# A change to a kernel

A Trainium2 kernel in Tile. Each change is traced through the code before it is run; then its result is given, and at the end why.

## The inputs

From the reference program:

~~~python
kernel_name = 'mk_decoder_preln_d1_seqx_r8_2adb53'
~~~

The reference program's inputs, by name, type and shape:

~~~text
x: float32 [32, 64, 512]
ctx_4096: float32 [32, 64, 512]
pos_BxS2: int32 [32, 64]
mask_BxSxS2_ik0: int32 [32, 64, 64]
L0_attn_in_proj_w: float32 [512, 2048]
L0_attn_conv_w: float32 [1024, 4]
L0_attn_conv_b: float32 [1024]
L0_attn_x_proj_w: float32 [64, 1024]
L0_attn_dt_proj_w: float32 [1024, 32]
L0_attn_dt_bias: float32 [1024]
L0_attn_A_log: float32 [1024, 16]
L0_attn_D_param: float32 [1024]
L0_attn_out_proj_w: float32 [512, 1024]
L0_attn_dt_ln_w: float32 [32]
L0_attn_B_ln_w: float32 [16]
L0_attn_C_ln_w: float32 [16]
L0_xattn_Wq: float32 [512, 4096]
L0_xattn_Wk: float32 [512, 1024]
L0_xattn_Wv: float32 [512, 1024]
L0_xattn_Wo: float32 [4096, 512]
L0_ffn_A_w: float32 [512, 512]
L0_ffn_B_w: float32 [512, 512]
L0_ffn_Wq_w: float32 [16, 512]
L0_ffn_keys: float32 [64, 16]
~~~

## The kernel

This version passes the check below.

~~~python
import math
from contextlib import ExitStack
import concourse.bass as bass
import concourse.tile as tile
from concourse import mybir
from concourse.masks import make_identity
from concourse._compat import with_exitstack
F32 = mybir.dt.float32
F32R = mybir.dt.float32r
I32 = mybir.dt.int32
AF = mybir.ActivationFunctionType
ALU = mybir.AluOpType
AX = mybir.AxisListType
PSUM = bass.MemoryType.PSUM
DRAM = bass.MemoryType.DRAM
P = 128
NB = 32
S = 64
D = 512
T = NB * S
DIN = 1024
NST = 16
DTR = 32
KT = D // P
CH = DIN // P
HEADS = 32
KVH = 8
HD = 128
NEXP = 64
RANK = 8
LOGSET = "natural_log_exp_and_others"
GM = 256
NBM = GM // S
NTM = GM // P
NBLK = GM // 32
GA = 512
NBA = GA // S
NTA = GA // P
@with_exitstack
def decoder_kernel(
    ctx: ExitStack,
    tc: tile.TileContext,
    x,
    ctxT,
    pos,
    mask,
    w_in,
    conv_w,
    conv_b,
    w_x,
    w_dt,
    a_log,
    d_par,
    w_out,
    ln_w,
    w_q,
    w_k,
    w_v,
    w_o,
    f_a,
    f_b,
    f_r,
    f_k,
    rope_tab,
    out,
):
    nc = tc.nc
    PE, DVE, ACT, POOL, SP = nc.tensor, nc.vector, nc.scalar, nc.gpsimd, nc.sync
    dram = ctx.enter_context(tc.tile_pool(name="dram", bufs=1, space=DRAM))
    x1_d = dram.tile([T, D], F32, name="x1_d")
    const = ctx.enter_context(tc.tile_pool(name="const", bufs=1))
    ident = const.tile([P, P], F32, name="ident")
    make_identity(nc, ident)
    ACT.preload_act_table_set(LOGSET)
    def rsqrt_newton(pool, ms, n, tag):
        lg = pool.tile([P, n], F32, tag=tag + "_lg", name=tag + "_lg")
        ACT.activation(lg, ms, AF.Ln)
        r0 = pool.tile([P, n], F32, tag=tag + "_r0", name=tag + "_r0")
        ACT.activation(r0, lg, AF.Exp, scale=-0.5)
        t = pool.tile([P, n], F32, tag=tag + "_t", name=tag + "_t")
        DVE.tensor_tensor(t, r0, r0, ALU.mult)
        DVE.tensor_tensor(t, t, ms, ALU.mult)
        DVE.tensor_scalar(t, t, -0.5, 1.5, ALU.mult, ALU.add)
        r = pool.tile([P, n], F32, tag=tag + "_r", name=tag + "_r")
        DVE.tensor_tensor(r, r0, t, ALU.mult)
        return r
    def layernorm(pool, xts, tag):
        n = len(xts)
        mv = pool.tile([P, n, 2], F32, tag=tag + "_mv", name=tag + "_mv")
        for j, xt in enumerate(xts):
            st = pool.tile([P, 6], F32, tag=tag + "_st", name=tag + "_st")
            DVE.bn_stats(st, xt)
            DVE.bn_aggr(mv[:, j, :], st)
        var = pool.tile([P, n], F32, tag=tag + "_var", name=tag + "_var")
        DVE.tensor_scalar(var, mv[:, :, 1], 1e-5, None, ALU.add)
        rstd = rsqrt_newton(pool, var, n, tag)
        return mv, rstd
    def mamba():
        with ExitStack() as mctx:
            wp = mctx.enter_context(tc.tile_pool(name="m_w", bufs=1))
            p1 = mctx.enter_context(tc.tile_pool(name="m_p1", bufs=1))
            p2 = mctx.enter_context(tc.tile_pool(name="m_p2", bufs=2))
            ep = mctx.enter_context(tc.tile_pool(name="m_e", bufs=4))
            ps_s = mctx.enter_context(tc.tile_pool(name="m_ps_s", bufs=2, space=PSUM))
            ps_m = mctx.enter_context(tc.tile_pool(name="m_ps_m", bufs=2, space=PSUM))
            ps_t = mctx.enter_context(tc.tile_pool(name="m_ps_t", bufs=2, space=PSUM))
            nw = DTR + 2 * NST
            wx = wp.tile([P, CH, nw], F32, name="wx")
            SP.dma_start(wx, w_x)
            wdt = wp.tile([DTR + 1, DIN], F32, name="wdt")
            SP.dma_start(wdt, w_dt)
            cw = wp.tile([P, CH, 4], F32, name="cw")
            SP.dma_start(cw, conv_w)
            cb = wp.tile([P, CH], F32, name="cb")
            SP.dma_start(cb, conv_b)
            dp = wp.tile([P, CH], F32, name="dp")
            SP.dma_start(dp, d_par)
            lnw = wp.tile([P, nw], F32, name="lnw")
            SP.dma_start(lnw, ln_w.unsqueeze(0).broadcast_to([P, nw]))
            alog = wp.tile([P, CH * NST], F32, name="alog")
            SP.dma_start(alog, a_log)
            a_neg = wp.tile([P, CH * NST], F32, name="a_neg")
            ACT.activation(a_neg, alog, AF.Exp)
            DVE.tensor_scalar(a_neg, a_neg, -1.0, None, ALU.mult)
            identr = wp.tile([P, P], F32R, name="identr")
            ACT.activation(identr, ident, AF.Copy)
            sel = wp.tile([P, 4, 4, 32], F32, name="sel")
            for q in range(4):
                for i in range(4):
                    POOL.tensor_scalar(
                        sel[:, q, i, :], ident[:, q * 32 : (q + 1) * 32], 1.0, None, ALU.mult
                    )
            delta = wp.tile([P, 32], F32, name="delta")
            DVE.tensor_tensor(delta, ident[:, 0:32], ident[:, 32:64], ALU.add)
            DVE.tensor_tensor(delta, delta, ident[:, 64:96], ALU.add)
            DVE.tensor_tensor(delta, delta, ident[:, 96:128], ALU.add)
            dtrT2 = []
            for i in range(2):
                t = wp.tile([DTR + 1, GM], F32, name=f"dtrT{i}")
                POOL.memset(t[DTR : DTR + 1, :], 1.0)
                dtrT2.append(t)
            class G:
                pass
            def front(g):
                v = G()
                r0 = g * GM
                xts = []
                for j in range(NTM):
                    xt = p1.tile([P, D], F32, tag=f"xt{j}", name="xt", bufs=1)
                    SP.dma_start(xt, x[r0 + j * P : r0 + (j + 1) * P, :])
                    xts.append(xt)
                mv, rstd = layernorm(p2, xts, "mln")
                xnT = p2.tile([P, KT, GM], F32, tag="xnT", name="xnT", bufs=2)
                for j in range(NTM):
                    xn = p2.tile([P, D], F32, tag="ab", name="xn", bufs=1)
                    DVE.tensor_scalar(
                        xn, xts[j], mv[:, j, 0:1], rstd[:, j : j + 1], ALU.subtract, ALU.mult
                    )
                    pt = ps_t.tile([P, KT, P], F32, tag="pt", name="pt")
                    for k in range(KT):
                        PE.transpose(pt[:, k, :], xn[:, k * P : (k + 1) * P], ident)
                    ACT.activation(xnT[:, :, j * P : (j + 1) * P], pt, AF.Copy)
                yield v
                xz = p2.tile([P, 2 * CH, GM], F32, tag="xz", name="xz", bufs=2)
                v.xc = xz[:, 0:CH, :]
                v.zs = xz[:, CH : 2 * CH, :]
                for c2 in range(CH):
                    pm = ps_m.tile([P, 2, NBM, S], F32, tag="pm", name="pm")
                    for h in range(2):
                        c = 2 * c2 + h
                        wi = p2.tile([P, KT, P], F32, tag="wi", name="wi", bufs=4)
                        SP.dma_start(wi, w_in[c])
                        for k in range(KT):
                            PE.matmul(
                                pm[:, h, :, :],
                                wi[:, k, :],
                                xnT[:, k, :],
                                start=(k == 0),
                                stop=(k == KT - 1),
                            )
                    if c2 >= CH // 2:
                        DVE.tensor_copy(
                            xz[:, 2 * c2 : 2 * c2 + 2, :].rearrange("p h t -> p (h t)"),
                            pm.rearrange("p h b t -> p (h b t)"),
                        )
                        if c2 % 2 == 1:
                            yield v
                        continue
                    for h in range(2):
                        c = 2 * c2 + h
                        acc = xz[:, c, :].rearrange("p (b t) -> p b t", t=S)
                        ACT.activation(
                            acc,
                            pm[:, h, :, :],
                            AF.Identity,
                            bias=cb[:, c : c + 1],
                            scale=cw[:, c, 3:4],
                        )
                        for k in range(3):
                            sh = 3 - k
                            DVE.scalar_tensor_tensor(
                                acc[:, :, sh:],
                                pm[:, h, :, : S - sh],
                                cw[:, c, k : k + 1],
                                acc[:, :, sh:],
                                ALU.mult,
                                ALU.add,
                            )
                    if c2 % 2 == 1:
                        yield v
                ACT.activation(xz, xz, AF.Silu)
                tc.keep_in_program_order(ACT.preload_act_table_set(LOGSET))
                pp = ps_t.tile([P, NTM, nw], F32, tag="pt", name="pp")
                for j in range(NTM):
                    for c in range(CH):
                        PE.matmul(
                            pp[:, j, :],
                            xz[:, c, j * P : (j + 1) * P],
                            wx[:, c, :],
                            start=(c == 0),
                            stop=(c == CH - 1),
                        )
                ssm = p2.tile([P, NTM, nw], F32, tag="ssm", name="ssm")
                ACT.activation(ssm, pp, AF.Copy)
                sq = p2.tile([P, NTM, nw], F32, tag="sq", name="sq", bufs=1)
                DVE.tensor_tensor(sq, ssm, ssm, ALU.mult)
                ms = p2.tile([P, 3, NTM], F32, tag="ms", name="ms")
                segs = [(0, DTR), (DTR, NST), (DTR + NST, NST)]
                for i, (o, n) in enumerate(segs):
                    DVE.tensor_reduce(ms[:, i, :], sq[:, :, o : o + n], AX.X, ALU.add)
                    DVE.tensor_scalar(ms[:, i, :], ms[:, i, :], 1.0 / n, 1e-6, ALU.mult, ALU.add)
                rs = rsqrt_newton(p2, ms.rearrange("p a b -> p (a b)"), 3 * NTM, "mrs")
                rsv = rs.rearrange("p (a b) -> p a b", a=3)
                for i, (o, n) in enumerate(segs):
                    DVE.tensor_tensor(
                        ssm[:, :, o : o + n],
                        ssm[:, :, o : o + n],
                        rsv[:, i, :].unsqueeze(2).broadcast_to([P, NTM, n]),
                        ALU.mult,
                    )
                DVE.tensor_tensor(
                    ssm, ssm, lnw.unsqueeze(1).broadcast_to([P, NTM, nw]), ALU.mult
                )
                v.dtrT = dtrT2[g % 2]
                pd = ps_t.tile([DTR, NTM, P], F32, tag="pt", name="pd")
                for j in range(NTM):
                    PE.transpose(pd[:, j, :], ssm[:, j, 0:DTR], ident)
                DVE.tensor_copy(v.dtrT[0:DTR, :], pd.rearrange("p a b -> p (a b)"))
                pc = ps_t.tile([NST, NTM, P], F32, tag="pt", name="pc")
                for j in range(NTM):
                    PE.transpose(pc[:, j, :], ssm[:, j, DTR + NST : nw], ident)
                cT = p2.tile([NST, GM], F32, tag="cT", name="cT", bufs=1)
                DVE.tensor_copy(cT, pc.rearrange("p a b -> p (a b)"))
                c_d = dram.tile([NBM, NST, S], F32, tag="c_d", name="c_d", bufs=2)
                SP.dma_start(
                    c_d.rearrange("b n t -> n b t"), cT.rearrange("n (b t) -> n b t", t=S)
                )
                v.crep = []
                for b in range(NBM):
                    cr = p2.tile([P, NST, S], F32, tag="crep", name="crep", bufs=7)
                    SP.dma_start(cr, c_d[b].unsqueeze(0).broadcast_to([P, NST, S]))
                    v.crep.append(cr)
                pb = ps_t.tile([P, NTM, 4, NST], F32, tag="pt", name="pb")
                for j in range(NTM):
                    for q in range(4):
                        PE.matmul(
                            pb[:, j, q, :],
                            sel[:, q].rearrange("p a b -> p (a b)"),
                            ssm[:, j, DTR : DTR + NST],
                            start=True,
                            stop=True,
                        )
                bst = p2.tile([P, NBLK, NST], F32R, tag="bst", name="bst")
                pbv = pb.rearrange("p j q n -> p (j q) n")
                ACT.activation(bst, pbv, AF.Copy)
                DVE.tensor_tensor(
                    bst[64:128], pbv[64:128], bst[64:128].bitcast(F32), ALU.subtract
                )
                v.dgs = []
                for bk in range(NBLK):
                    dg = p2.tile([P, NST, 32], F32R, tag="dg", name="dg", bufs=12)
                    DVE.tensor_tensor(
                        dg,
                        bst[:, bk, :].bitcast(F32).unsqueeze(2).broadcast_to([P, NST, 32]),
                        delta.unsqueeze(1).broadcast_to([P, NST, 32]),
                        ALU.mult,
                    )
                    v.dgs.append(dg)
                yield v
            def scan(g, v, c2):
                pdt = ps_m.tile([P, 2, GM], F32, tag="pm", name="pdt")
                for h in range(2):
                    c = 2 * c2 + h
                    PE.matmul(
                        pdt[:, h, :],
                        wdt[:, c * P : (c + 1) * P],
                        v.dtrT,
                        start=True,
                        stop=True,
                    )
                ab = p2.tile([P, 2, GM], F32, tag="ab", name="ab", bufs=1)
                ACT.activation(ab, pdt, AF.Abs)
                ACT.activation(ab, ab, AF.Exp, scale=-1.0)
                w1 = p2.tile([P, 2, GM], F32, tag="w1", name="w1", bufs=1)
                DVE.tensor_scalar(w1, ab, 1.0, None, ALU.add)
                lg = p2.tile([P, 2, GM], F32, tag="lg", name="lg", bufs=1)
                ACT.activation(lg, w1, AF.Ln)
                DVE.scalar_tensor_tensor(ab, w1, -1.0, ab, ALU.add, ALU.subtract)
                DVE.tensor_tensor(lg, lg, ab, ALU.subtract)
                dt = p2.tile([P, 2, GM], F32, tag="dt", name="dt")
                DVE.scalar_tensor_tensor(dt, pdt, 0.0, lg, ALU.max, ALU.add)
                dtx = p2.tile([P, 2, GM], F32, tag="w1", name="dtx", bufs=1)
                DVE.tensor_tensor(dtx, dt, v.xc[:, 2 * c2 : 2 * c2 + 2, :], ALU.mult)
                hl = p2.tile([P, 2 * NBLK, 2, 2, 32], F32R, tag="hl", name="hl", bufs=1)
                dtxv = (
                    dtx.rearrange("p h (b t) -> p (h b) t", t=32)
                    .unsqueeze(2)
                    .broadcast_to([P, 2 * NBLK, 2, 32])
                )
                ACT.activation(hl[:, :, :, 0, :], dtxv, AF.Copy)
                DVE.tensor_tensor(
                    hl[:, :, :, 1, :], dtxv, hl[:, :, :, 0, :].bitcast(F32), ALU.subtract
                )
                for h in range(2):
                    c = 2 * c2 + h
                    st = p2.tile([P, NBLK, P], F32R, tag="st", name="st", bufs=2)
                    for b4 in range(NBLK // 4):
                        pst = ps_t.tile([P, 4, P], F32R, tag="pt", name="pst")
                        for i in range(4):
                            src = hl[:, h * NBLK + b4 * 4 + i]
                            PE.transpose(
                                pst[:, i, :], src.rearrange("p a b t -> p (a b t)"), identr
                            )
                        if b4 == 0:
                            ACT.activation(
                                st[:, b4 * 4 : b4 * 4 + 4, :], pst.bitcast(F32), AF.Copy
                            )
                        else:
                            DVE.tensor_copy(st[:, b4 * 4 : b4 * 4 + 4, :], pst.bitcast(F32))
                    es = []
                    for o in range(2):
                        e = ep.tile([P, NBM, 8, S], F32, tag="e", name="e")
                        POOL.memset(e[:, :, :, 0:1], 0.0)
                        for n in range(8):
                            ci = c * NST + o * 8 + n
                            ACT.activation(
                                e[:, :, n, 1:],
                                dt[:, h, :].rearrange("p (b t) -> p b t", t=S)[:, :, 1:],
                                AF.Exp,
                                scale=a_neg[:, ci : ci + 1],
                            )
                        for b2 in range(NBM // 2):
                            pss = ps_s.tile([P, 2, 8, S], F32, tag="pss", name="pss")
                            for bb in range(2):
                                for u in range(2):
                                    bk = 4 * b2 + 2 * bb + u
                                    PE.matmul(
                                        pss[:, bb, :, u * 32 : u * 32 + 32],
                                        st[:, bk, :],
                                        v.dgs[bk][:, o * 8 : o * 8 + 8, :],
                                        start=True,
                                        stop=True,
                                    )
                            ev = e[:, 2 * b2 : 2 * b2 + 2].rearrange("p b n t -> p (b n t)")
                            DVE.tensor_tensor_scan(
                                ev,
                                ev,
                                pss.rearrange("p b n t -> p (b n t)"),
                                0.0,
                                ALU.mult,
                                ALU.add,
                            )
                        for b in range(NBM):
                            POOL.tensor_tensor(
                                e[:, b], e[:, b], v.crep[b][:, o * 8 : o * 8 + 8, :], ALU.mult
                            )
                        es.append(e)
                    POOL.dma_start(
                        out=es[0].rearrange("p b n t -> p (b n t)"),
                        in_=es[1].rearrange("p b n t -> p (b n t)"),
                        accum_op=ALU.add,
                    )
                    ys = p2.tile([P, NBM, S], F32, tag="ys", name="ys")
                    DVE.tensor_reduce(ys, es[0].rearrange("p b n t -> p b t n"), AX.X, ALU.add)
                    ysf = ys.rearrange("p b t -> p (b t)")
                    DVE.scalar_tensor_tensor(
                        ysf, v.xc[:, c, :], dp[:, c : c + 1], ysf, ALU.mult, ALU.add
                    )
                    yt = p2.tile([P, GM], F32, tag="yt", name="yt", bufs=12)
                    DVE.tensor_tensor(yt, ysf, v.zs[:, c, :], ALU.mult)
                    v.yt.append(yt)
            def back(g, v):
                r0 = g * GM
                pos_ = [ps_m.tile([P, D], F32, tag="pm", name="po") for _ in range(NTM)]
                for c in range(CH):
                    wo = p2.tile([P, D], F32, tag="wo", name="wo", bufs=4)
                    SP.dma_start(wo, w_out[c])
                    for j in range(NTM):
                        PE.matmul(
                            pos_[j],
                            v.yt[c][:, j * P : (j + 1) * P],
                            wo,
                            start=(c == 0),
                            stop=(c == CH - 1),
                        )
                for j in range(NTM):
                    xr = p2.tile([P, D], F32, tag="xr", name="xr", bufs=2)
                    SP.dma_start(xr, x[r0 + j * P : r0 + (j + 1) * P, :])
                    DVE.tensor_tensor(xr, pos_[j], xr, ALU.add)
                    SP.dma_start(x1_d[r0 + j * P : r0 + (j + 1) * P, :], xr)
            ng = T // GM
            cur = None
            for v in front(0):
                cur = v
            for g in range(ng):
                cur.yt = []
                gen = front(g + 1) if g + 1 < ng else iter(())
                nxt = None
                for c2 in range(CH // 2):
                    scan(g, cur, c2)
                    nxt = next(gen, nxt)
                    if c2 == CH // 2 - 1:
                        for nxt in gen:
                            pass
                back(g, cur)
                cur = nxt
    def attention():
        with ExitStack() as actx:
            wp = actx.enter_context(tc.tile_pool(name="a_w", bufs=1))
            p1 = actx.enter_context(tc.tile_pool(name="a_p1", bufs=1))
            p2 = actx.enter_context(tc.tile_pool(name="a_p2", bufs=2))
            p3 = actx.enter_context(tc.tile_pool(name="a_p3", bufs=3))
            ps_q = actx.enter_context(tc.tile_pool(name="a_ps_q", bufs=2, space=PSUM))
            ps_s = actx.enter_context(tc.tile_pool(name="a_ps_s", bufs=2, space=PSUM))
            ps_t = actx.enter_context(tc.tile_pool(name="a_ps_t", bufs=1, space=PSUM))
            ps_v = actx.enter_context(tc.tile_pool(name="a_ps_v", bufs=2, space=PSUM))
            ps_o = actx.enter_context(tc.tile_pool(name="a_ps_o", bufs=1, space=PSUM))
            fa = wp.tile([P, KT, D], F32, name="fa")
            SP.dma_start(fa, f_a)
            fb = wp.tile([P, KT, D], F32, name="fb")
            SP.dma_start(fb, f_b)
            fr = wp.tile([P, KT, NST], F32, name="fr")
            SP.dma_start(fr, f_r)
            fk = wp.tile([NST, NEXP], F32, name="fk")
            SP.dma_start(fk, f_k)
            neg = wp.tile([P, 1], F32, name="neg")
            DVE.memset(neg, -1e9 * math.sqrt(HD))
            SCALE = 1.0 / math.sqrt(HD)
            def split(pool, src, shape, tag, bufs, lo_engine, psum_src=False):
                hi = pool.tile(shape, F32R, tag=tag + "h", name=tag + "h", bufs=bufs)
                lo = pool.tile(shape, F32R, tag=tag + "l", name=tag + "l", bufs=bufs)
                ACT.activation(hi, src, AF.Copy)
                lo_engine.tensor_tensor(lo, src, hi.bitcast(F32), ALU.subtract)
                return hi, lo
            def load_split(src, shape, tag, bufs):
                stg = p2.tile(shape, F32, tag="stg", name="stg", bufs=2)
                SP.dma_start(stg, src)
                return split(p2, stg, shape, tag, bufs, POOL)
            for g in range(T // GA):
                r0 = g * GA
                b0 = g * NBA
                accs = []
                for j in range(NTA):
                    a = p1.tile([P, D], F32, tag=f"acc{j}", name="acc")
                    SP.dma_start(a, x1_d[r0 + j * P : r0 + (j + 1) * P, :])
                    accs.append(a)
                mv, rstd = layernorm(p2, accs, "aln")
                xh = p1.tile([P, KT, GA], F32R, tag="xh", name="xh")
                xl = p1.tile([P, KT, GA], F32R, tag="xl", name="xl")
                ch = p1.tile([P, KT, GA], F32R, tag="ch", name="ch")
                cl = p1.tile([P, KT, GA], F32R, tag="cl", name="cl")
                for j in range(NTA):
                    xn = p2.tile([P, D], F32, tag="t1", name="xn", bufs=2)
                    DVE.tensor_scalar(
                        xn, accs[j], mv[:, j, 0:1], rstd[:, j : j + 1], ALU.subtract, ALU.mult
                    )
                    pt = ps_t.tile([P, KT, P], F32, tag="pt", name="pt")
                    for k in range(KT):
                        PE.transpose(pt[:, k, :], xn[:, k * P : (k + 1) * P], ident)
                    js = slice(j * P, (j + 1) * P)
                    ACT.activation(xh[:, :, js], pt, AF.Copy)
                    DVE.tensor_tensor(xl[:, :, js], pt, xh[:, :, js].bitcast(F32), ALU.subtract)
                    stg = p2.tile([P, KT, P], F32, tag="stg", name="stgc", bufs=2)
                    SP.dma_start(
                        stg,
                        ctxT[:, r0 + j * P : r0 + (j + 1) * P].rearrange("(k p) t -> p k t", p=P),
                    )
                    ACT.activation(ch[:, :, js], stg, AF.Copy)
                    POOL.tensor_tensor(cl[:, :, js], stg, ch[:, :, js].bitcast(F32), ALU.subtract)
                cosT = p1.tile([P, GA], F32, tag="cosT", name="cosT")
                sinT = p1.tile([P, GA], F32, tag="sinT", name="sinT")
                for j in range(NTA):
                    pi = p2.tile([P, 1], I32, tag="pi", name="pi")
                    SP.dma_start(pi, pos[r0 + j * P : r0 + (j + 1) * P].unsqueeze(1))
                    cs = p2.tile([P, 2 * HD], F32, tag="cs", name="cs")
                    POOL.indirect_dma_start(
                        out=cs,
                        out_offset=None,
                        in_=rope_tab,
                        in_offset=bass.IndirectOffsetOnAxis(ap=pi[:, 0:1], axis=0),
                    )
                    pt = ps_t.tile([P, KT, P], F32, tag="pt", name="pcs")
                    for i in range(2):
                        PE.transpose(pt[:, i, :], cs[:, i * HD : (i + 1) * HD], ident)
                    ACT.activation(cosT[:, j * P : (j + 1) * P], pt[:, 0, :], AF.Copy)
                    ACT.activation(sinT[:, j * P : (j + 1) * P], pt[:, 1, :], AF.Copy)
                mk = p1.tile([P, NBA, S], I32, tag="mk", name="mk")
                for h in range(2):
                    SP.dma_start(mk[64 * h : 64 * h + 64], mask[:, b0 : b0 + NBA, :])
                mz = p1.tile([P, NBA, S], I32, tag="mz", name="mz")
                DVE.tensor_scalar(mz, mk, 0, None, ALU.is_equal)
                def mm3(o, lh, ll, rh, rl, first, last):
                    PE.matmul(o, lh, rh, start=first, stop=False)
                    PE.matmul(o, lh, rl, start=False, stop=False)
                    PE.matmul(o, ll, rh, start=False, stop=last)
                def rope(pq, outs):
                    t1 = p2.tile([P, GA], F32, tag="t1", name="t1", bufs=2)
                    DVE.tensor_tensor(t1, pq, cosT, ALU.mult)
                    qs = p2.tile([P, GA], F32, tag="qs", name="qs", bufs=2)
                    ACT.activation(qs[0:64], pq[64:128], AF.Copy)
                    ACT.activation(qs[64:128], pq[0:64], AF.Copy)
                    POOL.tensor_tensor(qs, qs, sinT, ALU.mult)
                    n = GA // len(outs)
                    for i, o in enumerate(outs):
                        POOL.tensor_tensor(
                            o,
                            t1[:, i * n : (i + 1) * n].rearrange("p (b t) -> p b t", t=S),
                            qs[:, i * n : (i + 1) * n].rearrange("p (b t) -> p b t", t=S),
                            ALU.add,
                        )
                vt = None
                for kv in range(KVH):
                    if kv % 2 == 0:
                        vh, vl = load_split(w_v[kv // 2, :, 0:2, :], [P, 2, 2 * HD], "wv0", 1)
                        vh2, vl2 = load_split(w_v[kv // 2, :, 2:4, :], [P, 2, 2 * HD], "wv1", 1)
                        vt = p2.tile([P, NTA, 2 * HD], F32, tag="vt", name="vt")
                        for j2 in range(NTA // 2):
                            pv = ps_q.tile([P, 2, 2 * HD], F32, tag="pq", name="pv")
                            for jj in range(2):
                                js = slice((2 * j2 + jj) * P, (2 * j2 + jj + 1) * P)
                                for k in range(KT):
                                    wh, wl = (vh, vl) if k < 2 else (vh2, vl2)
                                    mm3(
                                        pv[:, jj, :],
                                        ch[:, k, js],
                                        cl[:, k, js],
                                        wh[:, k % 2, :],
                                        wl[:, k % 2, :],
                                        k == 0,
                                        k == KT - 1,
                                    )
                            ACT.activation(vt[:, 2 * j2 : 2 * j2 + 2, :], pv, AF.Copy)
                    vo = (kv % 2) * HD
                    kh, kl = load_split(w_k[kv], [P, KT, HD], "wq", 3)
                    pk = ps_q.tile([P, GA], F32, tag="pq", name="pk")
                    for k in range(KT):
                        mm3(pk, kh[:, k, :], kl[:, k, :], ch[:, k, :], cl[:, k, :], k == 0, k == KT - 1)
                    kT = p2.tile([P, NBA, S], F32, tag="kT", name="kT")
                    rope(pk, [kT])
                    qTs = [
                        p2.tile([P, 4, 4, S], F32, tag="qT", name="qT", bufs=3)
                        for _ in range(NBA // 4)
                    ]
                    wos = []
                    for h in range(4):
                        qh, ql = load_split(w_q[kv * 4 + h], [P, KT, HD], "wq", 3)
                        pq = ps_q.tile([P, GA], F32, tag="pq", name="pq")
                        for k in range(KT):
                            mm3(pq, qh[:, k, :], ql[:, k, :], xh[:, k, :], xl[:, k, :], k == 0, k == KT - 1)
                        rope(pq, [q[:, :, h, :] for q in qTs])
                    for h in range(4):
                        wos.append(load_split(w_o[kv * 4 + h], [P, D], "wo", 5))
                    for u in range(NBA // 4):
                        qT = qTs[u]
                        pS = ps_s.tile([P, 2, 4, S], F32, tag="pS", name="pS")
                        for pr in range(2):
                            for b in range(4):
                                PE.matmul(
                                    pS[:, pr, b, :],
                                    qT[:, b, 2 * pr : 2 * pr + 2, :].rearrange("p h t -> p (h t)"),
                                    kT[:, u * 4 + b, :],
                                    start=True,
                                    stop=True,
                                )
                        DVE.copy_predicated(
                            pS,
                            mz[:, u * 4 : u * 4 + 4, :].unsqueeze(1).broadcast_to([P, 2, 4, S]),
                            neg.unsqueeze(2).unsqueeze(3).broadcast_to([P, 2, 4, S]),
                        )
                        pS8 = pS.rearrange("p a b t -> p (a b) t")
                        mx = p2.tile([P, 8], F32, tag="mx", name="mx")
                        DVE.tensor_reduce(mx, pS8, AX.X, ALU.max)
                        e = p2.tile([P, 8, S], F32, tag="e", name="e", bufs=2)
                        DVE.tensor_tensor(
                            e, pS8, mx.unsqueeze(2).broadcast_to([P, 8, S]), ALU.subtract
                        )
                        ACT.activation(e, e, AF.Exp, scale=SCALE)
                        sm = p2.tile([P, 8], F32, tag="sm", name="sm")
                        DVE.tensor_reduce(sm, e, AX.X, ALU.add)
                        DVE.reciprocal(sm, sm)
                        en = p2.tile([P, 2, 4, S], F32, tag="en", name="en", bufs=2)
                        POOL.tensor_tensor(
                            en.rearrange("p a b t -> p (a b) t"),
                            e,
                            sm.unsqueeze(2).broadcast_to([P, 8, S]),
                            ALU.mult,
                        )
                        pT = ps_t.tile([P, 2, 2, P], F32, tag="pt", name="pT")
                        for bp in range(2):
                            for pr in range(2):
                                PE.transpose(
                                    pT[:, bp, pr, :],
                                    en[:, pr, 2 * bp : 2 * bp + 2, :].rearrange("p b t -> p (b t)"),
                                    ident,
                                )
                        aT = p2.tile([P, 2, 2 * P], F32, tag="aT", name="aT", bufs=2)
                        ACT.activation(aT, pT.rearrange("p a b t -> p a (b t)"), AF.Copy)
                        xTh = p2.tile([P, 4, 4 * S], F32R, tag="xTh", name="xTh", bufs=2)
                        xTl = p2.tile([P, 4, 4 * S], F32R, tag="xTl", name="xTl", bufs=2)
                        for bb in range(2):
                            pv = ps_v.tile([P, 2, 4, S], F32, tag="pv", name="pav")
                            for bp in range(2):
                                PE.matmul(
                                    pv[:, bp].rearrange("p h t -> p (h t)"),
                                    vt[64 * bb : 64 * bb + 64, u * 2 + bp, vo : vo + HD],
                                    aT[64 * bb : 64 * bb + 64, bp, :],
                                    start=True,
                                    stop=True,
                                )
                            hv = xTh.rearrange("p h (c b t) -> p b c h t", b=2, t=S)[:, bb]
                            lv = xTl.rearrange("p h (c b t) -> p b c h t", b=2, t=S)[:, bb]
                            ACT.activation(hv, pv, AF.Copy)
                            DVE.tensor_tensor(lv, pv, hv.bitcast(F32), ALU.subtract)
                        for jj in range(2):
                            js = slice(jj * P, (jj + 1) * P)
                            po = ps_o.tile([P, D], F32, tag="po", name="po")
                            for h in range(4):
                                mm3(
                                    po,
                                    xTh[:, h, js],
                                    xTl[:, h, js],
                                    wos[h][0],
                                    wos[h][1],
                                    h == 0,
                                    h == 3,
                                )
                            a = accs[2 * u + jj]
                            DVE.tensor_tensor(a, po, a, ALU.add)
                mv, rstd = layernorm(p2, accs, "fln")
                x3T = p1.tile([P, KT, GA], F32, tag="x3T", name="x3T")
                for j in range(NTA):
                    xn = p2.tile([P, D], F32, tag="t1", name="xn3", bufs=2)
                    DVE.tensor_scalar(
                        xn, accs[j], mv[:, j, 0:1], rstd[:, j : j + 1], ALU.subtract, ALU.mult
                    )
                    pt = ps_t.tile([P, KT, P], F32, tag="pt", name="pt3")
                    for k in range(KT):
                        PE.transpose(pt[:, k, :], xn[:, k * P : (k + 1) * P], ident)
                    ACT.activation(x3T[:, :, j * P : (j + 1) * P], pt, AF.Copy)
                pr_ = ps_q.tile([P, GA], F32, tag="pq", name="prq")
                for k in range(KT):
                    PE.matmul(
                        pr_[0:NST, :], fr[:, k, :], x3T[:, k, :], start=(k == 0), stop=(k == KT - 1)
                    )
                rq = p2.tile([NST, GA], F32, tag="qs", name="rq", bufs=2)
                ACT.activation(rq, pr_[0:NST, :], AF.Copy)
                for j in range(NTA):
                    psc = ps_s.tile([P, NEXP], F32, tag="pS", name="psc")
                    PE.matmul(psc, rq[:, j * P : (j + 1) * P], fk, start=True, stop=True)
                    sc = p2.tile([P, NEXP], F32, tag="sc", name="sc")
                    ACT.activation(sc, psc, AF.Copy)
                    m1 = p2.tile([P, 8], F32, tag="m1", name="m1")
                    DVE.max(m1, sc)
                    s2 = p2.tile([P, NEXP], F32, tag="s2", name="s2")
                    DVE.match_replace(s2, m1, sc, -3.0e38)
                    m2 = p2.tile([P, 8], F32, tag="m2", name="m2")
                    DVE.max(m2, s2)
                    DVE.match_replace(s2, m2, s2, -3.0e38)
                    DVE.tensor_scalar(s2, s2, -3.0e38, None, ALU.is_equal)
                    DVE.tensor_scalar(sc, sc, m1[:, 0:1], None, ALU.subtract)
                    ACT.activation(sc, sc, AF.Exp)
                    DVE.tensor_tensor(sc, sc, s2, ALU.mult)
                    gs = p2.tile([P, 1], F32, tag="gs", name="gs")
                    DVE.tensor_reduce(gs, sc, AX.X, ALU.add)
                    DVE.reciprocal(gs, gs)
                    DVE.tensor_scalar(sc, sc, gs, None, ALU.mult)
                    pz = ps_v.tile([P, D], F32, tag="pv", name="pz")
                    for k in range(KT):
                        PE.matmul(
                            pz,
                            x3T[:, k, j * P : (j + 1) * P],
                            fa[:, k, :],
                            start=(k == 0),
                            stop=(k == KT - 1),
                        )
                    zg = p2.tile([P, NEXP, RANK], F32, tag="t1", name="zg", bufs=2)
                    DVE.tensor_tensor(
                        zg,
                        pz.rearrange("p (e r) -> p e r", r=RANK),
                        sc.unsqueeze(2).broadcast_to([P, NEXP, RANK]),
                        ALU.mult,
                    )
                    pt = ps_t.tile([P, KT, P], F32, tag="pt", name="ptz")
                    zf = zg.rearrange("p e r -> p (e r)")
                    for k in range(KT):
                        PE.transpose(pt[:, k, :], zf[:, k * P : (k + 1) * P], ident)
                    zT = p2.tile([P, KT, P], F32, tag="en", name="zT", bufs=2)
                    ACT.activation(zT, pt, AF.Copy)
                    po = ps_o.tile([P, D], F32, tag="po", name="pfo")
                    for k in range(KT):
                        PE.matmul(po, zT[:, k, :], fb[:, k, :], start=(k == 0), stop=(k == KT - 1))
                    ot = p2.tile([P, D], F32, tag="qs", name="ot", bufs=2)
                    DVE.scalar_tensor_tensor(ot, po, 2.0, accs[j], ALU.mult, ALU.add)
                    SP.dma_start(out[r0 + j * P : r0 + (j + 1) * P, :], ot)
    mamba()
    attention()
_OUT_SHAPE = (NB, S, D)
def _layout(np, i):
    def c(a):
        return np.ascontiguousarray(a)
    def slabs(w, n):
        k = w.shape[0] // P
        return c(w.reshape(k, P, -1, n).transpose(2, 1, 0, 3))
    def rows(w):
        return c(w.reshape(-1, P, w.shape[1]).transpose(1, 0, 2))
    def chan(v):
        return c(v.reshape(CH, P, -1).transpose(1, 0, 2).reshape(P, -1))
    a = {}
    a["x"] = c(i["x"].reshape(T, D))
    a["ctxT"] = c(i["ctx_4096"].reshape(T, D).T)
    a["pos"] = c(i["pos_BxS2"].reshape(T))
    a["mask"] = c(i["mask_BxSxS2_ik0"].transpose(1, 0, 2))
    a["w_in"] = slabs(i["L0_attn_in_proj_w"], P)
    a["conv_w"] = c(i["L0_attn_conv_w"].reshape(CH, P, 4).transpose(1, 0, 2))
    a["conv_b"] = chan(i["L0_attn_conv_b"])
    a["w_x"] = rows(i["L0_attn_x_proj_w"].T)
    a["w_dt"] = c(np.concatenate([i["L0_attn_dt_proj_w"].T, i["L0_attn_dt_bias"][None]], 0))
    a["a_log"] = chan(i["L0_attn_A_log"])
    a["d_par"] = chan(i["L0_attn_D_param"])
    a["w_out"] = c(i["L0_attn_out_proj_w"].T.reshape(CH, P, D))
    a["ln_w"] = np.concatenate(
        [i["L0_attn_dt_ln_w"], i["L0_attn_B_ln_w"], i["L0_attn_C_ln_w"]]
    )
    a["w_q"] = slabs(i["L0_xattn_Wq"], HD)
    a["w_k"] = slabs(i["L0_xattn_Wk"], HD)
    a["w_v"] = slabs(i["L0_xattn_Wv"], 2 * HD)
    a["w_o"] = c(i["L0_xattn_Wo"].reshape(HEADS, HD, D))
    a["f_a"] = rows(i["L0_ffn_A_w"].T)
    a["f_b"] = rows(i["L0_ffn_B_w"].T)
    a["f_r"] = rows(i["L0_ffn_Wq_w"].T)
    a["f_k"] = c(i["L0_ffn_keys"].T)
    inv = (
        np.float32(1.0)
        / np.float32(10000.0) ** (np.arange(0, HD, 2, dtype=np.float32) / np.float32(HD))
    ).astype(np.float32)
    fr = (np.arange(512, dtype=np.float32)[:, None] * inv[None, :]).astype(np.float32)
    cs, sn = np.cos(fr).astype(np.float32), np.sin(fr).astype(np.float32)
    a["rope_tab"] = c(np.concatenate([cs, cs, -sn, sn], 1))
    return a
def kernel(**inputs):
    import numpy as _np
    import concourse.bacc as _bacc
    from concourse.bass_utils import run_bass_kernel_spmd as _run
    laid = _layout(_np, {k: _np.asarray(v) for k, v in inputs.items()})
    nc = _bacc.Bacc("TRN2", target_bir_lowering=False, num_devices=1)
    arrays, args = {}, []
    for name, a in laid.items():
        arrays[f"in_{name}"] = a
        args.append(
            nc.dram_tensor(
                f"in_{name}", a.shape, mybir.dt.from_np(a.dtype), kind="ExternalInput"
            ).ap()
        )
    args.append(nc.dram_tensor("out_0", (T, D), F32, kind="ExternalOutput").ap())
    with tile.TileContext(nc) as tc:
        decoder_kernel(tc, *args)
    r = _run(nc, [arrays], core_ids=[0])
    return r.results[0]["out_0"].reshape(_OUT_SHAPE)
~~~

## The check

Each version is built for the chip and then run in the instruction-level simulator with its race detector on. The run must end, and the outputs must be finite and agree with the reference within bounds. A version can fail by a data race, a semaphore race, a deadlock, NaN or inf, wrong values, a read of memory that it has not written, or a refusal by the build. The simulator fills memory that was never written with NaN and refuses most reads of bytes that still belong to an earlier tile. Tile gives a tile its slot at its first write; tiles of one tag take their slots in the order in which the code first writes them, while other ready work may be reordered; a deadlock over slots is found when the kernel is built.

## Change 1, to the kernel above

~~~diff
--- before.py
+++ after.py
@@ -33,6 +33,9 @@
 NBM = GM // S
 NTM = GM // P
 NBLK = GM // 32
+NE = 6
+LAG = 1
+LAG_O = 1
 GA = 512
 NBA = GA // S
 NTA = GA // P
@@ -100,7 +103,7 @@
             wp = mctx.enter_context(tc.tile_pool(name="m_w", bufs=1))
             p1 = mctx.enter_context(tc.tile_pool(name="m_p1", bufs=1))
             p2 = mctx.enter_context(tc.tile_pool(name="m_p2", bufs=2))
-            ep = mctx.enter_context(tc.tile_pool(name="m_e", bufs=4))
+            ep = mctx.enter_context(tc.tile_pool(name="m_e", bufs=NE))
             ps_s = mctx.enter_context(tc.tile_pool(name="m_ps_s", bufs=2, space=PSUM))
             ps_m = mctx.enter_context(tc.tile_pool(name="m_ps_m", bufs=2, space=PSUM))
             ps_t = mctx.enter_context(tc.tile_pool(name="m_ps_t", bufs=2, space=PSUM))
@@ -121,7 +124,7 @@
             SP.dma_start(alog, a_log)
             a_neg = wp.tile([P, CH * NST], F32, name="a_neg")
             ACT.activation(a_neg, alog, AF.Exp)
-            DVE.tensor_scalar(a_neg, a_neg, -1.0, None, ALU.mult)
+            DVE.tensor_scalar(a_neg, a_neg, -1.0, -1e-25, ALU.mult, ALU.min)
             identr = wp.tile([P, P], F32R, name="identr")
             ACT.activation(identr, ident, AF.Copy)
             sel = wp.tile([P, 4, 4, 32], F32, name="sel")
@@ -143,6 +146,8 @@
                 pass
             def front(g):
                 v = G()
+                v.g = g
+                v.yt = []
                 r0 = g * GM
                 xts = []
                 for j in range(NTM):
@@ -150,7 +155,7 @@
                     SP.dma_start(xt, x[r0 + j * P : r0 + (j + 1) * P, :])
                     xts.append(xt)
                 mv, rstd = layernorm(p2, xts, "mln")
-                xnT = p2.tile([P, KT, GM], F32, tag="xnT", name="xnT", bufs=2)
+                xnT = p2.tile([P, KT, GM], F32, tag="xnT", name="xnT", bufs=1)
                 for j in range(NTM):
                     xn = p2.tile([P, D], F32, tag="ab", name="xn", bufs=1)
                     DVE.tensor_scalar(
@@ -179,9 +184,10 @@
                                 stop=(k == KT - 1),
                             )
                     if c2 >= CH // 2:
-                        DVE.tensor_copy(
+                        ACT.activation(
                             xz[:, 2 * c2 : 2 * c2 + 2, :].rearrange("p h t -> p (h t)"),
                             pm.rearrange("p h b t -> p (h b t)"),
+                            AF.Copy,
                         )
                         if c2 % 2 == 1:
                             yield v
@@ -256,9 +262,11 @@
                     c_d.rearrange("b n t -> n b t"), cT.rearrange("n (b t) -> n b t", t=S)
                 )
                 v.crep = []
-                for b in range(NBM):
-                    cr = p2.tile([P, NST, S], F32, tag="crep", name="crep", bufs=7)
-                    SP.dma_start(cr, c_d[b].unsqueeze(0).broadcast_to([P, NST, S]))
+                for b in range(NBM // 2):
+                    cr = p2.tile([P, 2, NST, S], F32, tag="crep", name="crep", bufs=3)
+                    SP.dma_start(
+                        cr, c_d[2 * b : 2 * b + 2].unsqueeze(0).broadcast_to([P, 2, NST, S])
+                    )
                     v.crep.append(cr)
                 pb = ps_t.tile([P, NTM, 4, NST], F32, tag="pt", name="pb")
                 for j in range(NTM):
@@ -311,6 +319,7 @@
                 DVE.scalar_tensor_tensor(dt, pdt, 0.0, lg, ALU.max, ALU.add)
                 dtx = p2.tile([P, 2, GM], F32, tag="w1", name="dtx", bufs=1)
                 DVE.tensor_tensor(dtx, dt, v.xc[:, 2 * c2 : 2 * c2 + 2, :], ALU.mult)
+                DVE.memset(dt.rearrange("p h (b t) -> p (h b) t", t=S)[:, :, 0:1], 1.0e28)
                 hl = p2.tile([P, 2 * NBLK, 2, 2, 32], F32R, tag="hl", name="hl", bufs=1)
                 dtxv = (
                     dtx.rearrange("p h (b t) -> p (h b) t", t=32)
@@ -331,21 +340,15 @@
                             PE.transpose(
                                 pst[:, i, :], src.rearrange("p a b t -> p (a b t)"), identr
                             )
-                        if b4 == 0:
-                            ACT.activation(
-                                st[:, b4 * 4 : b4 * 4 + 4, :], pst.bitcast(F32), AF.Copy
-                            )
-                        else:
-                            DVE.tensor_copy(st[:, b4 * 4 : b4 * 4 + 4, :], pst.bitcast(F32))
+                        ACT.activation(st[:, b4 * 4 : b4 * 4 + 4, :], pst.bitcast(F32), AF.Copy)
                     es = []
                     for o in range(2):
                         e = ep.tile([P, NBM, 8, S], F32, tag="e", name="e")
-                        POOL.memset(e[:, :, :, 0:1], 0.0)
                         for n in range(8):
                             ci = c * NST + o * 8 + n
                             ACT.activation(
-                                e[:, :, n, 1:],
-                                dt[:, h, :].rearrange("p (b t) -> p b t", t=S)[:, :, 1:],
+                                e[:, :, n, :],
+                                dt[:, h, :].rearrange("p (b t) -> p b t", t=S),
                                 AF.Exp,
                                 scale=a_neg[:, ci : ci + 1],
                             )
@@ -362,7 +365,7 @@
                                         stop=True,
                                     )
                             ev = e[:, 2 * b2 : 2 * b2 + 2].rearrange("p b n t -> p (b n t)")
-                            DVE.tensor_tensor_scan(
+                            sc = DVE.tensor_tensor_scan(
                                 ev,
                                 ev,
                                 pss.rearrange("p b n t -> p (b n t)"),
@@ -370,30 +373,40 @@
                                 ALU.mult,
                                 ALU.add,
                             )
-                        for b in range(NBM):
+                        for b2 in range(NBM // 2):
                             POOL.tensor_tensor(
-                                e[:, b], e[:, b], v.crep[b][:, o * 8 : o * 8 + 8, :], ALU.mult
+                                e[:, 2 * b2 : 2 * b2 + 2],
+                                e[:, 2 * b2 : 2 * b2 + 2],
+                                v.crep[b2][:, :, o * 8 : o * 8 + 8, :],
+                                ALU.mult,
                             )
                         es.append(e)
+                        if o == LAG_O and len(pend) >= LAG:
+                            with tc.issue_after(sc.ins):
+                                pend.pop(0)()
                     POOL.dma_start(
                         out=es[0].rearrange("p b n t -> p (b n t)"),
                         in_=es[1].rearrange("p b n t -> p (b n t)"),
                         accum_op=ALU.add,
                     )
-                    ys = p2.tile([P, NBM, S], F32, tag="ys", name="ys")
-                    DVE.tensor_reduce(ys, es[0].rearrange("p b n t -> p b t n"), AX.X, ALU.add)
-                    ysf = ys.rearrange("p b t -> p (b t)")
-                    DVE.scalar_tensor_tensor(
-                        ysf, v.xc[:, c, :], dp[:, c : c + 1], ysf, ALU.mult, ALU.add
-                    )
-                    yt = p2.tile([P, GM], F32, tag="yt", name="yt", bufs=12)
-                    DVE.tensor_tensor(yt, ysf, v.zs[:, c, :], ALU.mult)
-                    v.yt.append(yt)
+                    def fin(v=v, c=c, e0=es[0]):
+                        ys = p2.tile([P, NBM, S], F32, tag="ys", name="ys")
+                        DVE.tensor_reduce(ys, e0.rearrange("p b n t -> p b t n"), AX.X, ALU.add)
+                        ysf = ys.rearrange("p b t -> p (b t)")
+                        DVE.scalar_tensor_tensor(
+                            ysf, v.xc[:, c, :], dp[:, c : c + 1], ysf, ALU.mult, ALU.add
+                        )
+                        yt = p2.tile([P, GM], F32, tag="yt", name="yt", bufs=10)
+                        DVE.tensor_tensor(yt, ysf, v.zs[:, c, :], ALU.mult)
+                        v.yt.append(yt)
+                        if c == CH - 1:
+                            back(v.g, v)
+                    pend.append(fin)
             def back(g, v):
                 r0 = g * GM
                 pos_ = [ps_m.tile([P, D], F32, tag="pm", name="po") for _ in range(NTM)]
                 for c in range(CH):
-                    wo = p2.tile([P, D], F32, tag="wo", name="wo", bufs=4)
+                    wo = p2.tile([P, D], F32, tag="wo", name="wo", bufs=3)
                     SP.dma_start(wo, w_out[c])
                     for j in range(NTM):
                         PE.matmul(
@@ -404,16 +417,16 @@
                             stop=(c == CH - 1),
                         )
                 for j in range(NTM):
-                    xr = p2.tile([P, D], F32, tag="xr", name="xr", bufs=2)
+                    xr = p2.tile([P, D], F32, tag="xr", name="xr", bufs=1)
                     SP.dma_start(xr, x[r0 + j * P : r0 + (j + 1) * P, :])
                     DVE.tensor_tensor(xr, pos_[j], xr, ALU.add)
                     SP.dma_start(x1_d[r0 + j * P : r0 + (j + 1) * P, :], xr)
             ng = T // GM
+            pend = []
             cur = None
             for v in front(0):
                 cur = v
             for g in range(ng):
-                cur.yt = []
                 gen = front(g + 1) if g + 1 < ng else iter(())
                 nxt = None
                 for c2 in range(CH // 2):
@@ -422,8 +435,9 @@
                     if c2 == CH // 2 - 1:
                         for nxt in gen:
                             pass
-                back(g, cur)
                 cur = nxt
+            while pend:
+                pend.pop(0)()
     def attention():
         with ExitStack() as actx:
             wp = actx.enter_context(tc.tile_pool(name="a_w", bufs=1))
~~~

### Trace

1. The diff by hunk.
 - Constants NE=6, LAG=1, LAG_O=1.
 - Pool `m_e` goes from 4 to 6 buffers.
 - `a_neg` gains a `min` with -1e-25.
 - `front` sets `v.g` and `v.yt`.
 - `xnT` goes from 2 buffers to 1.
 - The z-half evacuation of `pm` moves from DVE to ACT.
 - `crep` becomes two tiles [P,2,16,64], bufs=3.
 - `dt` gets a DVE memset of 1e28 at each sequence start.
 - Both `st` evacuations are on ACT.
 - The Pool memset of `e` column 0 goes, and Exp covers all 64 columns.
 - The Pool products take two sequences each.
 - The channel tail becomes `fin`, queued in `pend` and popped under `tc.issue_after(sc.ins)`; `back` is called from it.
 - `yt` 12 to 10, `wo` 4 to 3, `xr` 2 to 1.
 - The driver loses `back(g, cur)` and drains `pend`.

2. Space, in bytes per partition. The change is +16384 (`e`), -4096 (`xnT`), -4096 (`crep`, 28672 to 24576), -2048 (`yt`), -2048 (`wo`), -2048 (`xr`), net +2048. The total therefore has to be formed.
 - `ident` 512.
 - `m_w`: 2048+4096+128+32+32+256+512+512+512+2048+128+2048 = 12352.
 - `m_p1`: 4096.
 - `m_p2` large tags: xnT 4096, ab 2048, xz 32768, wi 8192, ssm 1024, sq 512, cT 1024, crep 24576, bst 1024, dg 24576, w1 2048, lg 2048, dt 4096, hl 8192, st 8192, ys 2048, yt 10240, wo 6144, xr 2048 = 144896.
 - `m_e`: 6 x 8192 = 49152.
 - Small tags: seven of layernorm, `ms`, four of `mrs`, two buffers each, at 32 bytes: 768.

 The sum is 211776. The Trainium skill's SBUF page gives about 208 KiB usable, 212992. It fits by about 1,200 bytes if small tiles pad to 32 bytes per partition; wider padding would not leave that room. This is a thin margin rather than a shown overflow.

3. Does `e` column 0 still become zero? `DVE.memset(dt...[:, :, 0:1], 1.0e28)` hits 8 positions, h in 0..1 and b in 0..3, since 256 = 4 x 64. `a_neg` is at most -1e-25, so the Exp argument is at most -1000, which underflows to 0. The other way, -1e28 times `exp(a_log)` stays finite until the latter passes about 3e10, far above a usual decay coefficient. The scan computes 0 x state + u at each boundary, as before. All 64 columns for n = 0..7 are written by ACT before the scan, so no byte of `e` is left unwritten.

4. Does the 1e28 leak into anything else? `dtx` reads `dt` in the line above the memset, and `hl`, `st` come from `dtx`. Later readers of `dt` are only the Exp calls. Memset after read is WAR on a tracked tile, and Exp after memset is RAW across DVE and ACT, so Tile supplies the wait. No leak.

5. `crep`: the source `c_d[2*b:2*b+2]` is [2,16,64], broadcast to [P,2,16,64], matching the tile. The product for b2=1, o=1 uses e[:,2:4] as [P,2,8,64] and `v.crep[1][:, :, 8:16, :]`, the same shape. All SBUF, legal for GpSimd. Slots: group 0 takes 0 and 1; group 1 takes 2, then slot 0. Group 1's tiles are written in the part of `front(1)` drained after `scan(0, v, 3)`, so every reader of group 0 is already in the code. `fin` does not read `crep`. Closed.

6. ACT evacuations. `pm` to `xz` with Copy: PSUM read, fp32 SBUF write, 512 elements on each side. `st` through ACT for both b4 values keeps the form of the former b4==0 branch. The later in-place Silu depends on the copy through the same tile. Copy is in every table set by the skill's ScalarE page, so no table is missed.

7. `fin` by hand. c=0: `pend` empty at o==1, then appended. c=1: at o=1 the list has one entry, popped, `yt` for c=0. c=7 pops c=6. The c=7 closure waits until `scan(1, ., 0)`, h=0, o=1, where `yt` 7 is appended and `back(0, v)` runs with eight entries. For the last group, `while pend` runs c=7 and `back(7)`, inside the pools' lifetime. Defaults `v=v, c=c, e0=es[0]` bind the proper channel, and `pend` exists before `scan` is called.

8. Are the delayed reads of `xz` safe? Group 0's `xz` is read by the c=7 `fin` in `scan(1, ., 0)`. The first `next(gen)` of `front(2)` comes after that scan and stops before `xz`; the second allocates it, in group 0's slot. The reader precedes the new writer, so the release covers it.

9. `e` slots: at c=1, live are the earlier es[0] and es[1] plus two new ones, four of six. The accumulating DMA into es[0] precedes `fin`'s reduce in code, and Tile waits for its full completion. `yt`: eight per group, `back` traced right after the eighth; the ninth and tenth use free slots, later ones wait on its matmuls. Closed.

10. Could `back` deadlock inside a scan? It needs both `pm` slots (one bank each). `pdt` of scan(1,0) is last read by the `dt` computation, traced earlier. The next `pm` user waits on the `xr` adds, which are traced. PE work for `pos_` needs `yt` 7, after `sc` on DVE, after `pss` matmuls that need `ps_s` and `ps_t`, not `pm`. The `issue_after` edge points only to an already traced DVE instruction, `sc`, whose own inputs wait for nothing in this `fin` or `back`, so no cycle. PSUM stays at 2+2+2 banks.

11. `wo` with 3: c=3 waits for c=0's matmuls, whose `yt` exists. `xr` with 1: j=1 loads after the store of j=0 has completed. `xnT` with 1: the next group's first write follows all matmuls of the former `front`. All wait backwards; `x1_d` rows are stored before attention reads them, as tracked DRAM tile accesses.

12. Weighing: values, slots and order close on the printed lines. The riskiest new access is the deferred read of `xz` and es[0] in `fin`, closed by the pop at o==1 of the next channel, ahead of any reuse. What remains is the margin of about 1,200 bytes of step 2. The forecast is a pass, with a build refusal for space as the likeliest alternative.

Verdict before the run: it passes the check (chance of passing: 85 in 100).

### Result

The version passed the check.

## Why change 1 passed

A near version produced NaN or inf:

~~~text
NonfiniteError: dt.float32@dt_412_set:[[512, 128], [1, 256]]_scaled_and_biased has 512 nonfinite elements, 1.5625%
~~~

From that version to this one:

~~~diff
--- before.py
+++ after.py
@@ -125,5 +125,5 @@
             a_neg = wp.tile([P, CH * NST], F32, name="a_neg")
             ACT.activation(a_neg, alog, AF.Exp)
-            DVE.tensor_scalar(a_neg, a_neg, -1.0, -1e-36, ALU.mult, ALU.min)
+            DVE.tensor_scalar(a_neg, a_neg, -1.0, -1e-25, ALU.mult, ALU.min)
             identr = wp.tile([P, P], F32R, name="identr")
             ACT.activation(identr, ident, AF.Copy)
@@ -320,5 +320,5 @@
                 dtx = p2.tile([P, 2, GM], F32, tag="w1", name="dtx", bufs=1)
                 DVE.tensor_tensor(dtx, dt, v.xc[:, 2 * c2 : 2 * c2 + 2, :], ALU.mult)
-                DVE.memset(dt.rearrange("p h (b t) -> p (h b) t", t=S)[:, :, 0:1], 3.0e38)
+                DVE.memset(dt.rearrange("p h (b t) -> p (h b) t", t=S)[:, :, 0:1], 1.0e28)
                 hl = p2.tile([P, 2 * NBLK, 2, 2, 32], F32R, tag="hl", name="hl", bufs=1)
                 dtxv = (
~~~

The easiest place to break is the reset value that replaces the Pool memset of `e` column 0. ACT now forms `a_neg * dt` at t = 0 of each sequence, and the result must be finite yet negative enough for Exp to give 0. `1.0e28` with the `-1e-25` clamp gives at most -1000, so the scan's multiplier is 0. The product stays finite until `exp(a_log)` passes about 3.4e10.

The near version shows the upper side. It wrote `3.0e38`, which leaves fp32 range once the decay magnitude passes about 1.13. The message names the scaled and biased view of `dt`, [[512, 128], [1, 256]]. Its 512 nonfinite elements are 128 partitions times the 4 sequence starts, 1.5625% of 32768. Its clamp was not the fault: 1e-36 times 3.0e38 still gives -300. The smaller reset value makes the product finite, and raising the clamp to 1e-25 keeps even the weakest decay at -1000.

The deciding rule, that a nonfinite scaled and biased value in an activation fails, comes from the check and the message. The Trainium skill's ScalarE page says Exp maps -Inf to 0 on the chip, so the near version likely still resets there (not run).

`dtx` is computed before the memset, so the large value reaches only the Exp calls. The deferred `fin` is popped before any reuse of `xz` or `e`.

The trace in hindsight. Step 3 decided it: it tested both the underflow to 0 and the finite upper bound, the side on which the near version failed.

Step 10 is false where it says "PSUM stays at 2+2+2 banks". `pss` is [P, 2, 8, S], 1024 fp32 or 4096 bytes, so two banks a tile and four for `m_ps_s`. With two for `m_ps_m` and two for `m_ps_t` all 8 banks are used. The change alters no PSUM pool, so the outcome stands.

Step 2's sum recounts to 211776, with about 1,200 bytes left. Its doubt about padding of small tiles was a guess; the passed build settles that the pools fit. The pass also settles step 10's deadlock question for the build and simulator.

To carry over. When a large constant in an activation's input replaces a memset of its output, check the scaled product at both ends of the scale's range: large enough in magnitude for Exp to give 0, and still finite in fp32.
